# Gated decay-attention layer, memory cross-attention and quantised convolutional feed-forward over 16 groups

A Trainium2 kernel in raw Bass, and a series of changes to it. Each change is traced through the code, then its result is given.

The kernel processes 128 sequences as 16 groups of 8 in a software pipeline: `body(g)` works on group g+1 (projections), g (decay scores and values), g-1 (cross-attention) and g-2 (feed-forward). The sync queue issues the DMAs, PE does matmuls and transposes into PSUM, ACT and DVE evacuate and transform, and Pool does powers and gating. Each `Signal` is a semaphore with a fixed number of increments per group, so a wait is `group * per + events`. Each `Chain` makes an engine wait for its own last increment before a dependent instruction. `iterations` unrolls the first and last bodies and runs the middle ones, two per trip, inside `Fori`.

## The inputs

The reference program's inputs, by name, type and shape:

~~~text
x: float32 [128, 64, 128]
ctx_1024: float32 [128, 64, 128]
mask_Bx1xS2_ik1: int32 [128, 1, 64]
L0_attn_norm_w: float32 [128]
L0_attn_w_in: float32 [4624, 128]
L0_attn_conv_w: float32 [256, 4]
L0_attn_conv_b: float32 [256]
L0_attn_A_log: float32 [16]
L0_attn_dt_bias: float32 [16]
L0_attn_D_skip: float32 [256]
L0_attn_w_out: float32 [128, 256]
L0_attn_w_write: float32 [128, 128]
L0_attn_w_read: float32 [128, 128]
L0_attn_decay: float32 []
L0_xattn_Wq: float32 [128, 128]
L0_xattn_bq: float32 [128]
L0_xattn_Wk: float32 [128, 128]
L0_xattn_bk: float32 [128]
L0_xattn_Wv: float32 [128, 128]
L0_xattn_bv: float32 [128]
L0_xattn_Wo: float32 [128, 128]
L0_xattn_bo: float32 [128]
L0_xattn_g0: float32 [128]
L0_xattn_beta0: float32 [128]
L0_ffn_w1: float32 [512, 128]
L0_ffn_conv_w: float32 [512, 1, 3]
L0_ffn_conv_b: float32 [512]
L0_ffn_w2: float32 [128, 512]
~~~

## The kernel

This version passes the check below. Parts that the changes do not touch are left out, as marked.

~~~python
import concourse.bass as bass
from concourse import mybir
from contextlib import ExitStack
import numpy as np
F32 = mybir.dt.float32
BF16 = mybir.dt.bfloat16
I32 = mybir.dt.int32
ALU = mybir.AluOpType
ACT = mybir.ActivationFunctionType
AX = mybir.AxisListType
D = 128
L = 64
SEQS = 128
GS = 8
T = 4
GT = GS * L
NG = SEQS // GS
H = 16
E = 16
HH = H // 2
JJ = 2
K_CONV = 4
FF = 512
FB = FF // 128
UNITS = GS
HALF = GS // 2
TERM_ROW = 64
CUM_M_ROW = 96
DEC_K = CUM_M_ROW + HH
MASKED = -1.0e30
LOOP_FROM, LOOP_TO = 3, 13
V_MOVES = H
MAGIC = 12582912.0
LN_EPS = 1e-5
RMS_EPS = 1e-6
class Signal:
    def __init__(self, sem, per_group):
        self.sem, self.per = sem, per_group
    def wait(self, eng, group, events):
        if isinstance(group, int) and (group >= NG or self.per * group + events <= 0):
            return
        eng.wait_ge(self.sem, group * self.per + events)
    def value(self, eng, group, events):
        if isinstance(group, int):
            return group * self.per + events
        return eng.snap(group * self.per + events)
    def wait_value(self, eng, value):
        if not isinstance(value, int) or value > 0:
            eng.wait_ge(self.sem, value)
class Chain:
    def __init__(self, sem, per_group):
        self.sem, self.per, self.k = sem, per_group, 0
    def link(self, eng, group, ins):
        self.k = self.k % self.per + 1
        ins.then_inc(self.sem, 1)
        eng.wait_ge(self.sem, group * self.per + self.k)
A_XT, A_VAL, A_DT, A_GATE, A_VT, A_USES = 1, 2, 4, 5, 7, 8
C_OUT, C_ST, C_VV, C_K, C_ACC, C_VW, C_X1, C_Q, C_SC, C_EW, C_O, C_XQ = range(1, 13)
C_USES = C_XQ
D_H, D_U, D_QT, D_Y, D_USES = 1, (5, 6, 9, 11), (7, 8, 12, 13), (10, 14), 14
def active(group):
    return not isinstance(group, int) or 0 <= group < NG
def build(nc, x, ctx_t, mask, norm_w, wb, wc, w_val, w_gate, w_dt, conv_w, conv_b, d_skip, a_log, dt_bias,
          w_out, w_write, w_read, decay, wq, bq, wk, bk, wv_t, bv, wo, bo, g0, beta0,
          w1_t, f_conv_w, f_conv_b, w2_t, ident, dec_lhs, dec_rhs, scan_keep, mem_exp, mem_mask, out):
    ctx = ExitStack()
    with ctx:
        def sb(name, shape, dt=F32):
            return ctx.enter_context(nc.sbuf_tensor(name, shape, dt))
        def pb(name):
            return ctx.enter_context(nc.psum_tensor(name, [128, 512], F32))
        def sem(name):
            return ctx.enter_context(nc.semaphore(name))
        id_f = sb("id_f", [128, 128])
        id_b = sb("id_b", [128, 128], BF16)
        G = sb("G", [128, H, 128])
# ... lines 77 to 121 left out
        P = sb("P", [128, 2, H, HALF * L])
# ... lines 123 to 125 left out
        ML = sb("ML", [128, 2, 512])
        yd = sb("yd", [128, JJ, HALF * L])
        Yg = sb("Yg", [128, JJ, GT])
        x_res = sb("x_res", [128, T, 128])
# ... lines 130 to 134 left out
        SM = sb("SM", [128, T, 128])
# ... lines 136 to 177 left out
        s_pe0 = sem("pe_setup")
        def sig(name, per):
            return Signal(sem(name), per)
        x_loaded = sig("x_loaded", 16)
        ms_ready = sig("ms_ready", 1)
        rstd_ready = sig("rstd_ready", 1)
        xs_ready = sig("xs_ready", 1)
        a_mm = sig("a_mm", A_USES)
        a_read = sig("a_read", A_USES)
        conv_base = sig("conv_base", JJ)
        val_tanh = sig("val_tanh", JJ)
# ... lines 189 to 192 left out
        ln_ready = sig("ln_ready", 1)
        cum_ready = sig("cum_ready", 1)
        dec_loaded = [sig(f"dec_loaded{i}", 16 * (H + 2)) for i in range(2)]
        p_mm = sig("p_mm", H)
        p_copied = sig("p_copied", H)
        dec_mm = sig("dec_mm", UNITS)
        L_ready = sig("L_ready", UNITS)
        m_mm = sig("m_mm", UNITS)
        ML_ready = sig("ML_ready", UNITS)
        y_mm = sig("y_mm", UNITS)
        yd_ready = sig("yd_ready", 2)
        Yg_ready = sig("Yg_ready", 2)
        res_loaded = sig("res_loaded", 16)
        ctx_loaded = sig("ctx_loaded", 16)
        m_loaded = sig("m_loaded", 32)
        m01_ready = sig("m01_ready", 1)
        c_mm = sig("c_mm", C_USES)
        c_read = sig("c_read", C_USES)
        ve_ready = sig("ve_ready", 3)
        rs_ready = sig("rs_ready", 3)
        x1_ready = sig("x1_ready", 1)
        x1b_ready = sig("x1b_ready", 1)
        sc_ready = sig("sc_ready", 1)
        ew_ready = sig("ew_ready", 1)
        sum_ready = sig("sum_ready", 1)
        og_ready = sig("og_ready", 1)
        x2_ready = sig("x2_ready", 1)
        xq_ready = sig("xq_ready", 1)
        d_mm = sig("d_mm", D_USES)
        d_read = sig("d_read", D_USES)
        f_base = sig("f_base", FB)
        f_tanh = sig("f_tanh", FB)
        u_ready = sig("u_ready", FB)
        us_ready = sig("us_ready", T)
        qi_ready = sig("qi_ready", T)
        ve3_ready = sig("ve3_ready", 1)
        rs3_ready = sig("rs3_ready", 1)
        x3_ready = sig("x3_ready", 1)
        stored = sig("stored", 16)
        ch_z = Chain(sem("ch_z"), 3)
        ch_a = Chain(sem("ch_a"), 6)
        ch_c = Chain(sem("ch_c"), 18)
        ch_d = Chain(sem("ch_d"), 20)
        ch_exp = Chain(sem("ch_exp"), 1)
        wb_s = P[:, 0, 0:8, :].rearrange("p a b -> p (a b)").rearrange("p (h d) -> p h d", d=128)
        wc_s = P[:, 1, 0:8, :].rearrange("p a b -> p (a b)").rearrange("p (h d) -> p h d", d=128)
        w_write_s, w_read_s, wvt_s, wo_s = (u[:, 0, 128 * k:128 * k + 128] for k in range(4))
        bv_s, decay_s, a_log_s = u[:, 1, 0:1], u[:, 1, 1:2], u[0:H, 1, 2:3]
        w2_f = u[:, 2, :]
        ones, bv_cols, mem_exp_s, mem_mask_s = (u[:, 3, 128 * k:128 * k + 128] for k in range(4))
        w_mean, w_scale, w2_dequant, ln1p, log_gamma, e_decay = (
            ws[:, 0:2], ws[:, 2:4], ws[:, 4:5], ws[:, 5:6], ws[:, 6:7], ws[:, 7:8])
        def rows(ap, n=128):
            return bass.AP(ap.tensor, ap.offset, [[0, n], [1, ap.shape[0]]])
        loads = [
            (wb_s, wb), (wc_s, wc), (id_f[:, :], ident), (nw[:, :], norm_w), (a_log_s, a_log),
            (decay_s, rows(decay)), (mem_exp_s, mem_exp), (mem_mask_s, mem_mask),
            (w_write_s, w_write), (w_read_s, w_read), (wvt_s, wv_t), (wo_s, wo), (bv_s, bv),
            (w1[:, :], w1_t), (w2_f, w2_t), (wval[:, :, :], w_val),
            (wgate[:, :, :], w_gate), (wdt[:, :], w_dt), (cw[:, :, :], conv_w), (cb[:, :], conv_b),
            (dsk[:, :], d_skip), (dtb[:, :], dt_bias), (keep[:, :], scan_keep),
            (wout[:, :, :], w_out), (wq_s[:, :], wq), (wk_s[:, :], wk),
            (bq_s[:, :], bq), (bk_s[:, :], bk), (bo_b[:, :], rows(bo)),
            (g0_b[:, :], rows(g0)), (beta_b[:, :], rows(beta0)),
            (fcw[:, :, :], f_conv_w), (fcb[:, :], f_conv_b),
        ]
        for s in range(GS):
            loads.append((decL[0:DEC_K, s, :], dec_lhs))
            loads.append((decR[0:DEC_K, s, :], dec_rhs))
        ALL_LOADED = 16 * len(loads)
        POOL_ZEROED, ACT_SETUP, PE_SETUP, DVE_SETUP = 5, 8, 5, 22
        block = ctx.enter_context(nc.Block())
        def iterations(eng, body):
            for g in range(-1, LOOP_FROM):
                body(g, g % 2)
            with eng.Fori(0, LOOP_TO - LOOP_FROM - 1, 2) as i:
                for k in range(2):
                    body(i + (LOOP_FROM + k), (LOOP_FROM + k) % 2)
            for g in range(LOOP_TO, NG + 2):
                body(g, g % 2)
        def flat(ap):
            return ap.rearrange("p a b -> p (a b)")
        def seqs(ap):
            return ap.rearrange("p (s l) -> p s l", l=L)
        def tiles(ap):
            return ap.rearrange("p (t d) -> p t d", d=128)
        def each_tile(row):
            return row.unsqueeze(1).broadcast_to([128, T, 128])
        @block.sync
        def _(sp):
            def load_x(n):
                if active(n):
                    xs_ready.wait(sp, n - 1, 1)
                    sp.dma_start(x_in[:, :, :], x[n]).then_inc(x_loaded.sem, 16)
            def load_c(c):
                if active(c):
                    m01_ready.wait(sp, c - 1, 1)
                    for s in range(2):
                        row = mask[c, s].unsqueeze(0).broadcast_to([64, T, L])
                        sp.dma_start(m_in[64 * s:64 * s + 64, :, :], row).then_inc(m_loaded.sem, 16)
                    c_read.wait(sp, c - 1, C_ACC)
                    sp.dma_start(x_res[:, :, :], x[c]).then_inc(res_loaded.sem, 16)
                    c_mm.wait(sp, c - 1, C_VW)
                    sp.dma_start(ctxT[:, :], ctx_t[c]).then_inc(ctx_loaded.sem, 16)
            def move_v(n, par):
                if active(n):
                    transposed = a_mm.value(sp, n - 1, A_USES)
                    vT_ready.wait(sp, n, JJ)
                    a_mm.wait_value(sp, transposed)
                    for jj in range(JJ):
                        for q in range(4):
                            for h2 in range(2):
                                hh = 4 * jj + q
                                sp.dma_start(v_nat[E * hh:E * hh + E, :, h2, :],
                                             seqs(vT[par][32 * q + E * h2:32 * q + E * h2 + E, jj, :]))\
                                  .then_inc(v_nat_ready.sem, 16)
            def place_decay(n, half):
                if active(n):
                    if half == 0:
                        cum_ready.wait(sp, n, 1)
                    else:
                        dec_mm.wait(sp, n - 1, UNITS)
                    mine = slice(HALF * half, HALF * half + HALF)
                    for h in range(H):
                        lo = (h % HH) * L
                        sp.dma_start(decR[TERM_ROW + h:TERM_ROW + h + 1, mine, lo:lo + L],
                                     cum[h:h + 1, mine, :]).then_inc(dec_loaded[half].sem, 16)
                    for h2 in range(2):
                        sp.dma_start(decL[CUM_M_ROW:CUM_M_ROW + HH, mine, h2 * L:h2 * L + L],
                                     cum[h2 * HH:h2 * HH + HH, mine, :])\
                          .then_inc(dec_loaded[half].sem, 16)
            def store(d):
                if active(d):
                    x3_ready.wait(sp, d, 1)
                    sp.dma_start(out[d], x3[:, :, :]).then_inc(stored.sem, 16)
            for dst, src in loads:
                sp.dma_start(dst, src).then_inc(s_w, 16)
            load_x(0)
            def body(g, par):
                place_decay(g, 1)
                load_x(g + 2)
                move_v(g + 1, 1 - par)
                load_c(g)
                place_decay(g + 1, 0)
                store(g - 2)
            iterations(sp, body)
            stored.wait(sp, NG - 1, 16)
        @block.gpsimd
        def _(pool):
# ... lines 342 to 347 left out
            def z_pow(n):
                if active(n):
                    ms_ready.wait(pool, n, 1)
                    pool.tensor_tensor(rstd_a[:, :], ms_a[:, :], half_pow[:, :], ALU.pow)\
                        .then_inc(rstd_ready.sem, 1)
            def gate_y(g, par, half):
                if active(g):
                    yd_ready.wait(pool, g, half + 1)
                    a_read.wait(pool, g, A_GATE + 1)
                    c_mm.wait(pool, g - 1, C_OUT)
                    lo = half * HALF * L
                    pool.tensor_tensor(Yg[:, :, lo:lo + HALF * L], yd[:, :, :],
                                       gT[par][:, :, lo:lo + HALF * L], ALU.mult)\
                        .then_inc(Yg_ready.sem, 1)
            def c_pow(c, k):
                ve_ready.wait(pool, c, k)
                pool.tensor_tensor(rs_c[:, :], ve_c[:, :], half_pow[:, :], ALU.pow)\
                    .then_inc(rs_ready.sem, 1)
            def c_x1b(c):
                x1_ready.wait(pool, c, 1)
                pool.tensor_tensor(r1[:, :, :], x1[:, :, :], each_tile(beta_b[:, :]), ALU.add)\
                    .then_inc(x1b_ready.sem, 1)
            def d_pow(d):
                if active(d):
                    ve3_ready.wait(pool, d, 1)
                    pool.tensor_tensor(rs_d[:, :], ve_d[:, :], half_pow[:, :], ALU.pow)\
                        .then_inc(rs3_ready.sem, 1)
            pool.wait_ge(s_w, ALL_LOADED)
            z_pow(0)
            def body(g, par):
                gate_y(g - 1, 1 - par, 1)
                if active(g - 1):
                    c_pow(g - 1, 1)
                    c_x1b(g - 1)
                gate_y(g, par, 0)
                if active(g - 1):
                    c_pow(g - 1, 2)
                    c_pow(g - 1, 3)
                d_pow(g - 2)
                z_pow(g + 2)
            iterations(pool, body)
        @block.scalar
        def _(act):
# ... lines 391 to 402 left out
            def copy_p(n, half, pair):
                if not active(n):
                    return
                k = HH * half + pair
                p_mm.wait(act, n, k + 1)
                if pair == 0:
                    m_mm.wait(act, n - 1, HALF * (half + 1))
                act.activation(flat(P[:, half, 2 * pair:2 * pair + 2, :]), pP[k % 2][:, :], ACT.Copy)\
                   .then_inc(p_copied.sem, 1)
            def decay_exp(g, s):
                dec_mm.wait(act, g, s + 1)
                ML_ready.wait(act, g, s - 1)
                act.activation(Lm[:, s % 2, :], pDec[:, :], ACT.Exp).then_inc(L_ready.sem, 1)
            def conv_bias(n, jj):
                a_mm.wait(act, n, A_VAL + jj)
                vT_ready.wait(act, n, jj)
                act.activation(conv[:, :, :], seqs(pA[:, :]), ACT.Identity,
                               bias=cb[:, jj:jj + 1], scale=cw[:, jj, K_CONV - 1:K_CONV])\
                   .then_inc(conv_base.sem, 1)
            def value_tanh(n, jj):
                a_read.wait(act, n, A_VAL + jj)
                if jj == 0:
                    a_read.wait(act, n - 1, A_GATE + 1)
                act.activation(th_a[:, :], flat(conv[:, :, :]), ACT.Tanh, scale=0.5)\
                   .then_inc(val_tanh.sem, 1)
            def softplus_log(n):
                na_ready.wait(act, n, 1)
                cum_ready.wait(act, n - 1, 1)
                ch_exp.link(act, n, act.activation(na_dt[:, :], na_dt[:, :], ACT.Exp))
                act.activation(sp_dt[:, :], na_dt[:, :], ACT.Ln, bias=1.0).then_inc(ln_ready.sem, 1)
            def gate_tanh_step(n, jj):
                a_mm.wait(act, n, A_GATE + jj)
                if jj == 0:
                    vT_ready.wait(act, n, JJ)
                act.activation(th_a[:, :], pA[:, :], ACT.Tanh, scale=0.5).then_inc(gate_tanh.sem, 1)
            def place_v(n, par, half):
                a_mm.wait(act, n, A_VT + half)
                y_mm.wait(act, n - 2, UNITS)
                for h2 in range(2):
                    rows_h2 = slice(64 * h2, 64 * h2 + 64)
# ... lines 443 to 446 left out
            def ffn_bias(d, c):
                d_mm.wait(act, d, D_H + c)
                u_ready.wait(act, d, c)
                act.activation(fa[:, :, :], seqs(pD[:, :]), ACT.Identity,
                               bias=fcb[:, c:c + 1], scale=fcw[:, c, 1:2]).then_inc(f_base.sem, 1)
            def ffn_tanh(d, c):
                d_read.wait(act, d, D_H + c)
                act.activation(fth[:, :], flat(fa[:, :, :]), ACT.Tanh, scale=0.5).then_inc(f_tanh.sem, 1)
            def quant_hidden(d, t):
                us_ready.wait(act, d, t + 1)
                if t >= 2:
                    qi_ready.wait(act, d, t - 1)
                act.activation(qa[:, t % 2, :], pD[:, :], ACT.Copy, scale=us[:, t:t + 1], bias=MAGIC)\
                   .then_inc(d_read.sem, 1)
            def copy_qT(d, t):
                d_mm.wait(act, d, D_QT[t])
                if t >= 2:
                    d_mm.wait(act, d, D_Y[0])
                act.activation(flat(qiT[:, t % 2, :, :]), pD[:, 0:256].bitcast(BF16), ACT.Copy)\
                   .then_inc(d_read.sem, 1)
            def copy_c(c, use, dst, src, func=ACT.Copy, **kw):
                c_mm.wait(act, c, use)
                act.activation(dst, src, func, **kw).then_inc(c_read.sem, 1)
            def attention_exp(c):
                sc_ready.wait(act, c, 1)
                c_mm.wait(act, c - 1, C_EW)
                for s in range(2):
                    mine = slice(64 * s, 64 * s + 64)
                    last = act.activation(ew[mine, :, mine], sc[mine, :, :], ACT.Exp)
                last.then_inc(ew_ready.sem, 1)
            def body(g, par):
                n, c, d = g + 1, g - 1, g - 2
                A, B, C, Df = active(n), active(g), active(c), active(d)
                for s in range(UNITS):
# ... lines 481 to 540 left out
                    if Df and s < 2:
                        ffn_tanh(d, 2 * s + 1)
            iterations(act, body)
        @block.vector
        def _(dve):
            dve.wait_ge(s_w, ALL_LOADED)
            done = [0]
            def step0(ins):
                done[0] += 1
                ins.then_inc(s_dve0, 1)
                dve.wait_ge(s_dve0, done[0])
# ... lines 552 to 573 left out
            step0(dve.tensor_scalar(w2_dequant, ws[:, 1:2], 1.0 / 127.0, None, ALU.mult))
            assert done[0] == DVE_SETUP, done[0]
            dve.wait_ge(s_pool0, POOL_ZEROED)
            def stats(chain, group, src, st, mv):
                for t in range(T):
                    last = dve.bn_stats(st[:, t, :], src[:, t, :])
                chain.link(dve, group, last)
                dve.memset(pad[:, :], 0.0)
                for t in range(T):
                    last = dve.bn_aggr(mv[:, t, :], st[:, t, :])
                chain.link(dve, group, last)
            def normalise(dst, src, mv, rs):
                for t in range(T):
                    last = dve.tensor_scalar(dst[:, t, :], src[:, t, :], mv[:, t, 0:1], rs[:, t:t + 1],
                                             ALU.subtract, ALU.mult)
                return last
            def rms_scale(n):
                if not active(n):
                    return
                x_loaded.wait(dve, n, 16)
                stats(ch_z, n, x_in, st_a, mv_a)
                ch_z.link(dve, n, dve.tensor_tensor(ms_a[:, :], mv_a[:, :, 0], mv_a[:, :, 0], ALU.mult))
                dve.scalar_tensor_tensor(ms_a[:, :], ms_a[:, :], RMS_EPS, mv_a[:, :, 1], ALU.add, ALU.add)\
                   .then_inc(ms_ready.sem, 1)
                rstd_ready.wait(dve, n, 1)
                a_mm.wait(dve, n - 1, A_XT)
                for t in range(T):
                    last = dve.tensor_scalar(xs[:, t, :], x_in[:, t, :], rstd_a[:, t:t + 1], None, ALU.mult)
                last.then_inc(xs_ready.sem, 1)
            def norm_weight(n, par):
                a_mm.wait(dve, n, A_XT)
                m_mm.wait(dve, n - 2, UNITS)
                dve.tensor_scalar(flat(xnT[par][:, :, :]), pA[:, :], nw[:, 0:1], None, ALU.mult)\
                   .then_inc(a_read.sem, 1)
            def conv_taps(n, jj):
                conv_base.wait(dve, n, jj + 1)
                for back in range(1, K_CONV):
                    late = conv[:, :, back:]
                    ins = dve.scalar_tensor_tensor(
                        late, seqs(pA[:, :])[:, :, 0:L - back],
                        cw[:, jj, K_CONV - 1 - back:K_CONV - back], late, ALU.mult, ALU.add)
                    if back < K_CONV - 1:
                        ch_a.link(dve, n, ins)
                ins.then_inc(a_read.sem, 1)
            def value_silu(n, par, jj):
                val_tanh.wait(dve, n, jj + 1)
                v_nat_ready.wait(dve, n - 2, 16 * V_MOVES)
                dve.scalar_tensor_tensor(vT[par][:, jj, :], th_a[:, :], 1.0, flat(conv[:, :, :]),
                                         ALU.add, ALU.mult).then_inc(vT_ready.sem, 1)
            def softplus_arg(n):
                a_mm.wait(dve, n, A_DT)
                dve.tensor_scalar(z_dt[:, :], pA[0:H, :], dtb[:, 0:1], None, ALU.add).then_inc(a_read.sem, 1)
                a_read.wait(dve, n, A_DT)
                dve.scalar_tensor_tensor(na_dt[:, :], z_dt[:, :], -1.0, z_dt[:, :], ALU.mult, ALU.min)\
                   .then_inc(na_ready.sem, 1)
            def cumulate(n):
                ln_ready.wait(dve, n, 1)
                ch_a.link(dve, n, dve.scalar_tensor_tensor(z_dt[:, :], z_dt[:, :], 0.0, sp_dt[:, :],
                                                           ALU.max, ALU.add))
                ch_a.link(dve, n, dve.tensor_tensor_scan(sp_dt[:, :], keep[:, :], z_dt[:, :], 0.0,
                                                         ALU.mult, ALU.add))
                dec_mm.wait(dve, n - 1, HALF)
                dec_loaded[1].wait(dve, n - 1, 16 * (H + 2))
                dec_loaded[0].wait(dve, n - 1, 16 * (H + 2))
                dve.tensor_scalar(flat(cum[:, :, :]), sp_dt[:, :], neg_a[:, 0:1], None, ALU.mult)\
                   .then_inc(cum_ready.sem, 1)
            def gate_silu(n, par, jj):
                gate_tanh.wait(dve, n, jj + 1)
                Yg_ready.wait(dve, n - 2, 2)
                dve.scalar_tensor_tensor(gT[par][:, jj, :], th_a[:, :], 1.0, pA[:, :], ALU.add, ALU.mult)\
                   .then_inc(a_read.sem, 1)
            def decayed(g, s):
                m_mm.wait(dve, g, s + 1)
                L_ready.wait(dve, g, s + 1)
                y_mm.wait(dve, g, s - 1)
                dve.tensor_tensor(ML[:, s % 2, :], pM[:, :], Lm[:, s % 2, :], ALU.mult)\
                   .then_inc(ML_ready.sem, 1)
            def add_skip(g, par, half):
                if not active(g):
                    return
                y_mm.wait(dve, g, HALF * (half + 1))
                Yg_ready.wait(dve, g, half)
                w = HALF * L
                for jj in range(JJ):
                    last = dve.scalar_tensor_tensor(yd[:, jj, :], vT[par][:, jj, w * half:w * half + w],
                                                    dsk[:, jj:jj + 1], pY[:, w * jj:w * jj + w],
                                                    ALU.mult, ALU.add)
                last.then_inc(yd_ready.sem, 1)
            def mask_values(c):
                m_loaded.wait(dve, c, 32)
                dve.tensor_scalar(m01[:, :, :], m_in[:, :, :], 0.0, None, ALU.not_equal)
                dve.tensor_scalar(mneg[:, :, :], m_in[:, :, :], 0.0, -1.0e9, ALU.is_equal, ALU.mult)\
                   .then_inc(m01_ready.sem, 1)
            def memory_decay(c):
                c_mm.wait(dve, c, C_ST)
                dve.tensor_tensor(SM[:, :, :], tiles(pC[:, :]), each_tile(mem[:, :]), ALU.mult)\
                   .then_inc(c_read.sem, 1)
            def first_norm(c):
# ... lines 672 to 675 left out
                c_read.wait(dve, c, C_ACC)
                stats(ch_c, c, r1, st_c, mv_c)
                dve.tensor_scalar(ve_c[:, :], mv_c[:, :, 1], LN_EPS, None, ALU.add).then_inc(ve_ready.sem, 1)
                rs_ready.wait(dve, c, 1)
                normalise(x1, r1, mv_c, rs_c).then_inc(x1_ready.sem, 1)
            def scale_q(c):
                c_mm.wait(dve, c, C_Q)
                dve.tensor_scalar(qT[:, :], pC[:, :], bq_s[:, 0:1], float(D) ** -0.5, ALU.add, ALU.mult)\
                   .then_inc(c_read.sem, 1)
            def mask_scores(c):
# ... lines 686 to 688 left out
                c_read.wait(dve, c, C_SC)
                ch_c.link(dve, c, dve.tensor_tensor(flat(sc[:, :, :]), flat(sc[:, :, :]), flat(mneg[:, :, :]),
                                                    ALU.add))
                ch_c.link(dve, c, dve.tensor_reduce(mx[:, :], sc[:, :, :], AX.X, ALU.max))
                dve.tensor_tensor(sc[:, :, :], sc[:, :, :], mx[:, :].unsqueeze(2).broadcast_to([128, T, L]),
                                  ALU.subtract).then_inc(sc_ready.sem, 1)
            def softmax_sum(c):
                ew_ready.wait(dve, c, 1)
                ch_c.link(dve, c, dve.tensor_reduce(sw[:, :], ew[:, :, :], AX.X, ALU.add))
                ch_c.link(dve, c, dve.reciprocal(sw[:, :], sw[:, :]))
            def second_norms(c, par):
                c_mm.wait(dve, c, C_O)
# ... lines 701 to 704 left out
                c_read.wait(dve, c, C_O)
                stats(ch_c, c, o, st_c, mv_c)
                dve.tensor_scalar(ve_c[:, :], mv_c[:, :, 1], LN_EPS, None, ALU.add).then_inc(ve_ready.sem, 1)
                rs_ready.wait(dve, c, 2)
                ch_c.link(dve, c, normalise(o, o, mv_c, rs_c))
                ch_c.link(dve, c, dve.tensor_tensor(o[:, :, :], o[:, :, :], each_tile(g0_b[:, :]), ALU.mult))
                x1b_ready.wait(dve, c, 1)
                ch_c.link(dve, c, dve.tensor_tensor(o[:, :, :], o[:, :, :], r1[:, :, :], ALU.add))
                stats(ch_c, c, o, st_c, mv_c)
                dve.tensor_scalar(ve_c[:, :], mv_c[:, :, 1], LN_EPS, None, ALU.add).then_inc(ve_ready.sem, 1)
                rs_ready.wait(dve, c, 3)
                ch_c.link(dve, c, normalise(x2[par], o, mv_c, rs_c))
            def quantise(c, par):
                ch_c.link(dve, c, dve.tensor_reduce(am[:, :], x2[par][:, :, :], AX.X, ALU.max,
                                                    apply_absolute_value=True))
                ch_c.link(dve, c, dve.tensor_scalar(am[:, :], am[:, :], 1e-5, 1.0 / 127.0, ALU.max, ALU.mult))
                ch_c.link(dve, c, dve.reciprocal(qs[:, :], am[:, :]))
                for t in range(T):
                    last = dve.tensor_scalar(o[:, t, :], x2[par][:, t, :], qs[:, t:t + 1], MAGIC,
                                             ALU.mult, ALU.add)
                ch_c.link(dve, c, last)
                for t in range(T):
                    last = dve.tensor_scalar(o[:, t, :], o[:, t, :], MAGIC, am[:, t:t + 1],
                                             ALU.subtract, ALU.mult)
                last.then_inc(xq_ready.sem, 1)
            def ffn_taps(d, c):
                f_base.wait(dve, d, c + 1)
                h = seqs(pD[:, :])
                ch_d.link(dve, d, dve.scalar_tensor_tensor(fa[:, :, 1:], h[:, :, 0:L - 1], fcw[:, c, 0:1],
                                                           fa[:, :, 1:], ALU.mult, ALU.add))
                dve.scalar_tensor_tensor(fa[:, :, 0:L - 1], h[:, :, 1:], fcw[:, c, 2:3],
                                         fa[:, :, 0:L - 1], ALU.mult, ALU.add).then_inc(d_read.sem, 1)
            def ffn_silu(d, c):
                f_tanh.wait(dve, d, c + 1)
                d_mm.wait(dve, d - 1, D_USES)
                dve.scalar_tensor_tensor(u[:, c, :], fth[:, :], 1.0, flat(fa[:, :, :]), ALU.add, ALU.mult)\
                   .then_inc(u_ready.sem, 1)
            def hidden_scale(d, t):
                d_mm.wait(dve, d, D_U[t])
                ch_d.link(dve, d, dve.tensor_reduce(um[:, t:t + 1], pD[:, :], AX.X, ALU.max,
                                                    apply_absolute_value=True))
                ch_d.link(dve, d, dve.tensor_scalar(ud[:, t:t + 1], um[:, t:t + 1], 0.5, 1e-5, ALU.mult, ALU.max))
                ch_d.link(dve, d, dve.tensor_scalar(um[:, t:t + 1], ud[:, t:t + 1], 2.0 / 127.0, None, ALU.mult))
                dve.reciprocal(us[:, t:t + 1], um[:, t:t + 1]).then_inc(us_ready.sem, 1)
            def hidden_int(d, t):
                d_read.wait(dve, d, D_U[t])
                if t >= 2:
                    d_mm.wait(dve, d, D_QT[t - 2])
                dve.tensor_scalar(qi[:, t % 2, :], qa[:, t % 2, :], MAGIC, None, ALU.subtract)\
                   .then_inc(qi_ready.sem, 1)
# ... lines 755 to 770 left out
            rms_scale(0)
            def body(g, par):
                n, c, d = g + 1, g - 1, g - 2
                A, B, C, Df = active(n), active(g), active(c), active(d)
# ... lines 775 to 840 left out
        def _(pe):
# ... lines 842 to 858 left out
            def a_turn(n, use):
                a_read.wait(pe, n, use - 1)
            def c_turn(c, use):
                c_read.wait(pe, c, use - 1)
            def d_turn(d, use):
                d_read.wait(pe, d, use - 1)
# ... lines 865 to 879 left out
            def decay(g, s):
                dec_loaded[s // HALF].wait(pe, g, 16 * (H + 2))
                L_ready.wait(pe, g, s)
                pe.matmul(pDec[:, :], decL[0:DEC_K, s, :], decR[0:DEC_K, s, :], start=True, stop=True)\
                  .then_inc(dec_mm.sem, 1)
            def scores(g, par, s):
                if s % HALF == 0:
                    p_copied.wait(pe, g, HH * (s // HALF + 1))
                ML_ready.wait(pe, g, s)
                l0 = (s % HALF) * L
# ... lines 890 to 893 left out
            def head_values(g, par, s):
# ... lines 895 to 897 left out
                if s % HALF == 0:
                    a_read.wait(pe, g, A_VT + s // HALF)
                    yd_ready.wait(pe, g, s // HALF)
                for hh in range(HH):
                    jj, q = hh // 4, hh % 4
# ... lines 903 to 906 left out
            def transpose4(bank, src, ident_t):
                for t in range(T):
                    last = pe.transpose(bank[:, 128 * t:128 * t + 128], src[:, t, :], ident_t)
                return last
            def x_transposed(n):
                xs_ready.wait(pe, n, 1)
                a_turn(n, A_XT)
                transpose4(pA, xs, id_f[:, :]).then_inc(a_mm.sem, 1)
            def project(n, par, use, lhs, out_ap):
                a_turn(n, use)
                pe.matmul(out_ap, lhs, flat(xnT[par][:, :, :]), start=True, stop=True).then_inc(a_mm.sem, 1)
            def v_transposed(n, half):
                v_nat_ready.wait(pe, n, 16 * V_MOVES)
                a_turn(n, A_VT + half)
                for k in range(HALF):
                    s = HALF * half + k
                    last = pe.transpose(pA[:, 128 * k:128 * k + 128], flat(v_nat[:, s, :, :]), id_f[:, :])
                last.then_inc(a_mm.sem, 1)
            def output_projection(c):
                Yg_ready.wait(pe, c, 2)
                c_turn(c, C_OUT)
                pe.matmul(pC[:, :], wout[:, 0, :], Yg[:, 0, :], start=True, stop=False)
                pe.matmul(pC[:, :], wout[:, 1, :], Yg[:, 1, :], start=False, stop=True).then_inc(c_mm.sem, 1)
            def out_tile(t, later=0):
                return outT[:, 128 * t + later:128 * t + 128 + later]
            def bank(b, t):
                return b[:, 128 * t:128 * t + 128]
            def memory_scores(c):
                c_turn(c, C_ST)
                for t in range(T):
                    last = pe.matmul(bank(pC, t), out_tile(t), out_tile(t), start=True, stop=True)
                last.then_inc(c_mm.sem, 1)
            def memory_values(c):
                c_turn(c, C_VV)
                for t in range(T):
                    last = pe.matmul(bank(pC, t), out_tile(t, 1), wmem[:, :], start=True, stop=True)
                last.then_inc(c_mm.sem, 1)
            def keys(c):
                ctx_loaded.wait(pe, c, 16)
                c_turn(c, C_K)
                pe.matmul(pC[:, :], wk_s[:, :], ctxT[:, :], start=True, stop=True).then_inc(c_mm.sem, 1)
            def memory_read(c):
                c_turn(c, C_ACC)
                for t in range(T):
                    pe.matmul(bank(pC, t), out_tile(t), id_f[:, :], start=True, stop=False)
                    last = pe.matmul(bank(pC, t), SM[:, t, :], vv[:, t, :], start=False, stop=True)
                last.then_inc(c_mm.sem, 1)
            def context_values(c):
                c_turn(c, C_VW)
                for t in range(T):
                    last = pe.matmul(bank(pC, t), ctxT[:, 128 * t:128 * t + 128], wvo[:, :],
                                     start=True, stop=True)
                last.then_inc(c_mm.sem, 1)
            def x1_transposed(c):
                x1_ready.wait(pe, c, 1)
                c_turn(c, C_X1)
                transpose4(pC, x1, id_f[:, :]).then_inc(c_mm.sem, 1)
            def queries(c):
                c_turn(c, C_Q)
                pe.matmul(pC[:, :], wq_s[:, :], x1T[:, :], start=True, stop=True).then_inc(c_mm.sem, 1)
# ... lines 967 to 973 left out
            def weights_transposed(c):
                ew_ready.wait(pe, c, 1)
                c_turn(c, C_EW)
                transpose4(pC, ew, id_f[:, :]).then_inc(c_mm.sem, 1)
            def attend(c):
                c_turn(c, C_O)
                for t in range(T):
                    last = pe.matmul(bank(pC, t), ewT[:, t, :], vw[:, t, :], start=True, stop=True)
                last.then_inc(c_mm.sem, 1)
            def quantised_transposed(c):
                xq_ready.wait(pe, c, 1)
                c_turn(c, C_XQ)
                transpose4(pC, o, id_f[:, :]).then_inc(c_mm.sem, 1)
            def ffn_up(d, c):
                if c == 0:
                    c_read.wait(pe, d, C_XQ)
                d_turn(d, D_H + c)
                pe.matmul(pD[:, :], w1[:, 128 * c:128 * c + 128], xqT[:, :], start=True, stop=True)\
                  .then_inc(d_mm.sem, 1)
            def hidden_transposed(d, t):
                u_ready.wait(pe, d, FB)
                d_turn(d, D_U[t])
                for c in range(FB):
                    last = pe.transpose(bank(pD, c), u[:, c, 128 * t:128 * t + 128], id_f[:, :])
                last.then_inc(d_mm.sem, 1)
# ... lines 999 to 1005 left out
            def ffn_down(d, pair):
# ... lines 1007 to 1012 left out
                last.then_inc(d_mm.sem, 1)
            def body(g, par):
                n, c, d = g + 1, g - 1, g - 2
                A, B, C, Df = active(n), active(g), active(c), active(d)
                for s in range(UNITS):
                    pn, pp, half, pair = ((g, par, 1, 2 * s) if s < HALF else
                                          (n, 1 - par, 0, 2 * (s - HALF)))
                    if B:
                        decay(g, s)
# ... lines 1022 to 1036 left out
                    if s == 0:
                        head_values(c, 1 - par, UNITS - 1)
                    else:
                        head_values(g, par, s - 1)
                    if A:
# ... lines 1042 to 1065 left out
                            ffn_up(d, 2 * s + 1)
                        if s == 2:
                            hidden_transposed(d, 0)
                        if s == 3:
                            ints_transposed(d, 0)
                        if s == 4:
                            hidden_transposed(d, 2)
                        if s == 5:
                            hidden_transposed(d, 3)
                        if s == 6:
                            ints_transposed(d, 3)
                    if C:
                        if s == 0:
                            output_projection(c)
                        if s == 1:
                            memory_values(c)
                        if s == 2:
                            memory_read(c)
                        if s == 3:
                            x1_transposed(c)
                        if s == 4:
                            attention_scores(c)
                        if s == 5:
                            weights_transposed(c)
                        if s == 7:
                            quantised_transposed(c)
            iterations(pe, body)
        for chain in (ch_z, ch_a, ch_c, ch_d, ch_exp):
            assert chain.k == chain.per
def layouts(inp):
    a = {k: np.asarray(v) for k, v in inp.items()}
    pre, xat, ffn = "L0_attn_", "L0_xattn_", "L0_ffn_"
    def col(v):
        return v.reshape(-1, 1)
    def channels(w):
        w = w.reshape(2, JJ, 4, E, *w.shape[1:])
        return np.moveaxis(w, 1, 3).transpose(1, 0, 2, 3, *range(4, w.ndim)).reshape(128, JJ, *w.shape[4:])
    w_in = a[pre + "w_in"]
    di = H * E
    val, gate = w_in[:di], w_in[di:2 * di]
    b_rows = w_in[2 * di:2 * di + H * 128].reshape(H, 128, D)
    c_rows = w_in[2 * di + H * 128:2 * di + 2 * H * 128].reshape(H, 128, D)
    j, i = np.meshgrid(np.arange(128), np.arange(128), indexing="ij")
    same = (i // L) == (j // L)
    dec_lhs = np.zeros((DEC_K, 128), np.float32)
    dec_rhs = np.zeros((DEC_K, HH, L), np.float32)
    eye = np.eye(L, dtype=np.float32)
    dec_lhs[0:L] = np.concatenate([eye, eye], 1)
    for m in range(L):
        dec_rhs[m, :, :m] = MASKED
    for h2 in range(2):
        dec_lhs[TERM_ROW + HH * h2:TERM_ROW + HH * h2 + HH, L * h2:L * h2 + L] = 1.0
    for hh in range(HH):
        dec_rhs[CUM_M_ROW + hh, hh, :] = -1.0
    keep = np.ones((H, GT), np.float32)
    keep[:, ::L] = 0.0
    return {
        "x": a["x"].reshape(NG, T, 128, D).transpose(0, 2, 1, 3),
        "ctx_t": a["ctx_1024"].reshape(NG, GT, D).transpose(0, 2, 1),
        "mask": a["mask_Bx1xS2_ik1"].reshape(NG, T, 2, L).transpose(0, 2, 1, 3),
        "norm_w": col(a[pre + "norm_w"]),
        "wb": b_rows.transpose(1, 0, 2),
# ... lines 1128 to 1161 left out
def kernel(**inputs):
    import concourse.bacc as _bacc
    from concourse.bass_utils import run_bass_kernel_spmd as _run
    nc = _bacc.Bacc("TRN2", target_bir_lowering=False, num_devices=1)
    arrays, args = {}, {}
    for name, a in layouts(inputs).items():
        a = np.ascontiguousarray(a)
        arrays[f"in_{name}"] = a
        args[name] = nc.dram_tensor(f"in_{name}", a.shape, mybir.dt.from_np(a.dtype), kind="ExternalInput").ap()
    args["out"] = nc.dram_tensor("out_x", (NG, 128, T, D), F32, kind="ExternalOutput").ap()
    build(nc, **args)
    r = _run(nc, [arrays], core_ids=[0])
    y = r.results[0]["out_x"]
    return y.transpose(0, 2, 1, 3).reshape(SEQS, L, D)
~~~

## The check

Each version is built for the chip and then run in the instruction-level simulator with its race detector on. The run must end, and the outputs must be finite and agree with the reference within bounds. A version can fail by a data race (a PSUM bank conflict among them), a semaphore race, a deadlock, NaN or inf, wrong values, a read of memory that it has not written, or a refusal by the build. The simulator fills memory that was never written with NaN and refuses most reads of bytes that still belong to an earlier tile.

## Change 1, to the kernel above

This one passes the check and is taken as given; a later change starts from it.

~~~diff
--- before.py
+++ after.py
@@ -296,9 +296,8 @@
                     sp.dma_start(ctxT[:, :], ctx_t[c]).then_inc(ctx_loaded.sem, 16)
             def move_v(n, par):
                 if active(n):
-                    transposed = a_mm.value(sp, n - 1, A_USES)
                     vT_ready.wait(sp, n, JJ)
-                    a_mm.wait_value(sp, transposed)
+                    a_mm.wait(sp, n - 1, A_USES)
                     for jj in range(JJ):
                         for q in range(4):
                             for h2 in range(2):
~~~

## Change 2, to the kernel above

This one passes the check and is taken as given; a later change starts from it.

~~~diff
--- before.py
+++ after.py
@@ -632,7 +632,6 @@
                                                            ALU.max, ALU.add))
                 ch_a.link(dve, n, dve.tensor_tensor_scan(sp_dt[:, :], keep[:, :], z_dt[:, :], 0.0,
                                                          ALU.mult, ALU.add))
-                dec_mm.wait(dve, n - 1, HALF)
                 dec_loaded[1].wait(dve, n - 1, 16 * (H + 2))
                 dec_loaded[0].wait(dve, n - 1, 16 * (H + 2))
                 dve.tensor_scalar(flat(cum[:, :, :]), sp_dt[:, :], neg_a[:, 0:1], None, ALU.mult)\
~~~

## Change 3, on top of change 2

~~~diff
--- before.py
+++ after.py
@@ -28,7 +28,6 @@
 CUM_M_ROW = 96
 DEC_K = CUM_M_ROW + HH
 MASKED = -1.0e30
-LOOP_FROM, LOOP_TO = 3, 13
 V_MOVES = H
 MAGIC = 12582912.0
 LN_EPS = 1e-5
@@ -231,7 +230,7 @@
         stored = sig("stored", 16)
         ch_z = Chain(sem("ch_z"), 3)
         ch_a = Chain(sem("ch_a"), 6)
-        ch_c = Chain(sem("ch_c"), 18)
+        ch_c = Chain(sem("ch_c"), 16)
         ch_d = Chain(sem("ch_d"), 20)
         ch_exp = Chain(sem("ch_exp"), 1)
         wb_s = P[:, 0, 0:8, :].rearrange("p a b -> p (a b)").rearrange("p (h d) -> p h d", d=128)
@@ -263,12 +262,12 @@
         POOL_ZEROED, ACT_SETUP, PE_SETUP, DVE_SETUP = 5, 8, 5, 22
         block = ctx.enter_context(nc.Block())
         def iterations(eng, body):
-            for g in range(-1, LOOP_FROM):
+            for g in range(-1, 2):
                 body(g, g % 2)
-            with eng.Fori(0, LOOP_TO - LOOP_FROM - 1, 2) as i:
-                for k in range(2):
-                    body(i + (LOOP_FROM + k), (LOOP_FROM + k) % 2)
-            for g in range(LOOP_TO, NG + 2):
+            with eng.Fori(0, NG - 5, 2) as i:
+                for par in range(2):
+                    body(i + (2 + par), par)
+            for g in range(NG - 2, NG + 2):
                 body(g, g % 2)
         def flat(ap):
             return ap.rearrange("p a b -> p (a b)")
@@ -308,10 +307,9 @@
                                   .then_inc(v_nat_ready.sem, 16)
             def place_decay(n, half):
                 if active(n):
-                    if half == 0:
-                        cum_ready.wait(sp, n, 1)
-                    else:
-                        dec_mm.wait(sp, n - 1, UNITS)
+                    read = dec_mm.value(sp, n - 1, HALF * (half + 1))
+                    cum_ready.wait(sp, n, 1)
+                    dec_mm.wait_value(sp, read)
                     mine = slice(HALF * half, HALF * half + HALF)
                     for h in range(H):
                         lo = (h % HH) * L
@@ -1089,8 +1087,6 @@
                         if s == 7:
                             quantised_transposed(c)
             iterations(pe, body)
-        for chain in (ch_z, ch_a, ch_c, ch_d, ch_exp):
-            assert chain.k == chain.per
 def layouts(inp):
     a = {k: np.asarray(v) for k, v in inp.items()}
     pre, xat, ffn = "L0_attn_", "L0_xattn_", "L0_ffn_"
~~~

The change moves the Fori bounds in iterations, makes place_decay wait on both cum_ready and dec_mm, sets ch_c's per-group count to 16 and drops the closing chain assertions. Two things are to be checked: whether place_decay writes each half of decL and decR only after the previous group's decay matmuls have read it, and whether every ch_c link waits for its own increment.

`decay(g, s)` reads `decL[0:DEC_K, s, :]` and `decR[0:DEC_K, s, :]` and adds one to `dec_mm`, eight per group. `place_decay(n, half)` now waits for 8(n-1) + 4(half+1): 8n-4 before it writes slots 0 to 3, and 8n before slots 4 to 7. For n = 0 these are -4 and 0, and `wait_value` skips them, as no earlier group exists. Each half is written after the previous group's reads of it.

`ch_c` is linked 18 times per group: six in three `stats` calls, two in `mask_scores`, two in `softmax_sum`, four more in `second_norms`, four in `quantise`. `quantise` reads the `x2[par]` of link 14, so its links are 15 to 18, and `dve.reciprocal(qs[:, :], am[:, :])` is the 17th. With 16, `self.k % self.per + 1` gives 1 there, and group 0 waits for 1 while the count is already 16.

The next `tensor_scalar` takes `qs[:, t:t + 1]` as its scalar with nothing ordering it behind the reciprocal. The Trainium skill's page "VectorE: DVE Perf Modes" says that such a scalar is read stale without a semaphore. Link 18 likewise waits for 2, but comes one step later.

Verdict: it fails with a data race.

Result: the version failed with a data race.

~~~text
RaceCondition: Single-core race (core 0)
READ(qs) without proper synchronization with prior op WRITE(qs) which is DVE instruction #199, but this READ is only synchronized with DVE instructions through #198.
Prior Instruction I-2317 : DVE Reciprocal wait:S[ch_c]>=16 out=[dt.float32@qs_set:[[4, 128], [1, 4]]] in=[dt.float32@am_set:[[4, 128], [1, 4]]]  update:S[ch_c]++1
Current Instruction I-2319 : DVE TensorScalarPtr wait:S[ch_c]>=1 out=[dt.float32@o_set:[[512, 128], [1, 128]]] in=[dt.float32@x2_0_set:[[512, 128], [1, 128]], dt.float32@qs_set:[[4, 128], [1, 1]], 12582912] op0=AluOpType.mult reverse0=False op1=AluOpType.add reverse1=False apply_transpose=False is_tensor_scalar_addr=False is_scalar_tensor_tensor=False is_tensor_tensor_scan=False negate_second_output=False 
~~~

## Change 4, on top of change 1

~~~diff
--- before.py
+++ after.py
@@ -28,7 +28,6 @@
 CUM_M_ROW = 96
 DEC_K = CUM_M_ROW + HH
 MASKED = -1.0e30
-LOOP_FROM, LOOP_TO = 3, 13
 V_MOVES = H
 MAGIC = 12582912.0
 LN_EPS = 1e-5
@@ -40,13 +39,6 @@
         if isinstance(group, int) and (group >= NG or self.per * group + events <= 0):
             return
         eng.wait_ge(self.sem, group * self.per + events)
-    def value(self, eng, group, events):
-        if isinstance(group, int):
-            return group * self.per + events
-        return eng.snap(group * self.per + events)
-    def wait_value(self, eng, value):
-        if not isinstance(value, int) or value > 0:
-            eng.wait_ge(self.sem, value)
 class Chain:
     def __init__(self, sem, per_group):
         self.sem, self.per, self.k = sem, per_group, 0
@@ -263,12 +255,12 @@
         POOL_ZEROED, ACT_SETUP, PE_SETUP, DVE_SETUP = 5, 8, 5, 22
         block = ctx.enter_context(nc.Block())
         def iterations(eng, body):
-            for g in range(-1, LOOP_FROM):
+            for g in range(-1, 2):
                 body(g, g % 2)
-            with eng.Fori(0, LOOP_TO - LOOP_FROM - 1, 2) as i:
-                for k in range(2):
-                    body(i + (LOOP_FROM + k), (LOOP_FROM + k) % 2)
-            for g in range(LOOP_TO, NG + 2):
+            with eng.Fori(0, NG - 5, 2) as i:
+                for par in range(2):
+                    body(i + (2 + par), par)
+            for g in range(NG - 2, NG + 2):
                 body(g, g % 2)
         def flat(ap):
             return ap.rearrange("p a b -> p (a b)")
@@ -307,10 +299,11 @@
                                   .then_inc(v_nat_ready.sem, 16)
             def place_decay(n, half):
                 if active(n):
-                    if half == 0:
-                        cum_ready.wait(sp, n, 1)
-                    else:
-                        dec_mm.wait(sp, n - 1, UNITS)
+                    read = n * UNITS + HALF * (half + 1) - UNITS
+                    read = read if isinstance(n, int) else sp.snap(read)
+                    cum_ready.wait(sp, n, 1)
+                    if not isinstance(n, int) or read > 0:
+                        sp.wait_ge(dec_mm.sem, read)
                     mine = slice(HALF * half, HALF * half + HALF)
                     for h in range(H):
                         lo = (h % HH) * L
@@ -631,7 +624,6 @@
                                                            ALU.max, ALU.add))
                 ch_a.link(dve, n, dve.tensor_tensor_scan(sp_dt[:, :], keep[:, :], z_dt[:, :], 0.0,
                                                          ALU.mult, ALU.add))
-                dec_mm.wait(dve, n - 1, HALF)
                 dec_loaded[1].wait(dve, n - 1, 16 * (H + 2))
                 dec_loaded[0].wait(dve, n - 1, 16 * (H + 2))
                 dve.tensor_scalar(flat(cum[:, :, :]), sp_dt[:, :], neg_a[:, 0:1], None, ALU.mult)\
@@ -1089,8 +1081,6 @@
                         if s == 7:
                             quantised_transposed(c)
             iterations(pe, body)
-        for chain in (ch_z, ch_a, ch_c, ch_d, ch_exp):
-            assert chain.k == chain.per
 def layouts(inp):
     a = {k: np.asarray(v) for k, v in inp.items()}
     pre, xat, ffn = "L0_attn_", "L0_xattn_", "L0_ffn_"
~~~

The change moves the Fori bounds, gives place_decay an inline dec_mm threshold beside cum_ready, and removes cumulate's dec_mm wait, the value helpers and the chain assertions. Two things are to be checked: whether iterations runs every group once with matching parity and valid wait thresholds, and whether place_decay's threshold covers all earlier decay reads of the half of decL and decR it overwrites.

The unrolled head runs g = -1, 0, 1. `Fori(0, NG - 5, 2)` gives i = 0, 2, ..., 10, so the loop runs g = 2 to 13, and the tail runs 14 to 17. Since i is even, i+2 gets parity 0 and i+3 parity 1. In the loop `active` is always true: the smallest group is d = g-2 = 0 and the largest is `load_x(g + 2)` = 15, both real. `d_mm.wait(dve, d - 1, D_USES)` gives -14 + 14 = 0 at d = 0, which is met at once. Every g runs once with its own parity.

`decay(g, s)` reads slot s and adds one to `dec_mm`, eight per group. `read` is 8n-4 for half 0, which covers s = 0 to 3 of group n-1, and 8n for half 1, which covers all eight. At n = 0 the values are -4 and 0 and the wait is skipped, with no earlier reader.

The wait dropped from `cumulate` leaves `cum` guarded by both `dec_loaded` waits: 18 DMAs per half, 16*18 = 288 each, complete before it is rewritten. `move_v` already uses `a_mm.wait`, so it needs neither deleted helper.

Verdict: it passes the check.

Result: the version passed the check.

## Change 5, on top of change 4

~~~diff
--- before.py
+++ after.py
@@ -39,6 +39,13 @@
         if isinstance(group, int) and (group >= NG or self.per * group + events <= 0):
             return
         eng.wait_ge(self.sem, group * self.per + events)
+    def value(self, eng, group, events):
+        if isinstance(group, int):
+            return group * self.per + events
+        return eng.snap(group * self.per + events)
+    def wait_value(self, eng, value):
+        if not isinstance(value, int) or value > 0:
+            eng.wait_ge(self.sem, value)
 class Chain:
     def __init__(self, sem, per_group):
         self.sem, self.per, self.k = sem, per_group, 0
@@ -223,7 +230,7 @@
         stored = sig("stored", 16)
         ch_z = Chain(sem("ch_z"), 3)
         ch_a = Chain(sem("ch_a"), 6)
-        ch_c = Chain(sem("ch_c"), 18)
+        ch_c = Chain(sem("ch_c"), 16)
         ch_d = Chain(sem("ch_d"), 20)
         ch_exp = Chain(sem("ch_exp"), 1)
         wb_s = P[:, 0, 0:8, :].rearrange("p a b -> p (a b)").rearrange("p (h d) -> p h d", d=128)
@@ -288,8 +295,9 @@
                     sp.dma_start(ctxT[:, :], ctx_t[c]).then_inc(ctx_loaded.sem, 16)
             def move_v(n, par):
                 if active(n):
+                    transposed = a_mm.value(sp, n - 1, A_USES)
                     vT_ready.wait(sp, n, JJ)
-                    a_mm.wait(sp, n - 1, A_USES)
+                    a_mm.wait_value(sp, transposed)
                     for jj in range(JJ):
                         for q in range(4):
                             for h2 in range(2):
@@ -299,11 +307,9 @@
                                   .then_inc(v_nat_ready.sem, 16)
             def place_decay(n, half):
                 if active(n):
-                    read = n * UNITS + HALF * (half + 1) - UNITS
-                    read = read if isinstance(n, int) else sp.snap(read)
+                    read = dec_mm.value(sp, n - 1, HALF * (half + 1))
                     cum_ready.wait(sp, n, 1)
-                    if not isinstance(n, int) or read > 0:
-                        sp.wait_ge(dec_mm.sem, read)
+                    dec_mm.wait_value(sp, read)
                     mine = slice(HALF * half, HALF * half + HALF)
                     for h in range(H):
                         lo = (h % HH) * L
@@ -624,6 +630,7 @@
                                                            ALU.max, ALU.add))
                 ch_a.link(dve, n, dve.tensor_tensor_scan(sp_dt[:, :], keep[:, :], z_dt[:, :], 0.0,
                                                          ALU.mult, ALU.add))
+                dec_mm.wait(dve, n - 1, HALF)
                 dec_loaded[1].wait(dve, n - 1, 16 * (H + 2))
                 dec_loaded[0].wait(dve, n - 1, 16 * (H + 2))
                 dve.tensor_scalar(flat(cum[:, :, :]), sp_dt[:, :], neg_a[:, 0:1], None, ALU.mult)\
~~~

The change restores the Signal value helpers and uses them in move_v and place_decay, puts cumulate's dec_mm wait back, and sets ch_c's per-group count to 16. Two things are to be checked: whether every ch_c link waits for the increment of the instruction just issued, and whether place_decay's dec_mm value covers the previous group's reads of the half of decL and decR being overwritten.

`Chain.link` computes `self.k % self.per + 1`, increments once and waits for `group * self.per + self.k`. The links on `ch_c` in one group are 18: three `stats` calls give six, `mask_scores` two, `softmax_sum` two, `second_norms` four of its own and `quantise` four. `quantise` consumes `x2[par]`, written at link 14, so it holds links 15 to 18. Link 16 in group 0 waits for 16. Link 17, on `dve.reciprocal(qs[:, :], am[:, :])`, wraps to k = 1 and waits for 1, already passed.

The following `tensor_scalar` reads `qs[:, t:t + 1]` while the reciprocal may still be in flight. The Trainium skill's page "VectorE: DVE Perf Modes" says that queue order does not make such a same-engine read safe. Link 18 waits for 2, so the second loop's reads of `o` are unguarded too, one step later.

`dec_mm.value(sp, n - 1, HALF * (half + 1))` is 8n-4 or 8n, with eight increments per group, so slots 0 to 3 and 4 to 7 are each rewritten after their reads. That place holds; the unordered read of `qs` stays.

Verdict: it fails with a data race.

Result: the version failed with a data race.

~~~text
RaceCondition: Single-core race (core 0)
READ(qs) without proper synchronization with prior op WRITE(qs) which is DVE instruction #199, but this READ is only synchronized with DVE instructions through #198.
Prior Instruction I-2319 : DVE Reciprocal wait:S[ch_c]>=16 out=[dt.float32@qs_set:[[4, 128], [1, 4]]] in=[dt.float32@am_set:[[4, 128], [1, 4]]]  update:S[ch_c]++1
Current Instruction I-2321 : DVE TensorScalarPtr wait:S[ch_c]>=1 out=[dt.float32@o_set:[[512, 128], [1, 128]]] in=[dt.float32@x2_0_set:[[512, 128], [1, 128]], dt.float32@qs_set:[[4, 128], [1, 1]], 12582912] op0=AluOpType.mult reverse0=False op1=AluOpType.add reverse1=False apply_transpose=False is_tensor_scalar_addr=False is_scalar_tensor_tensor=False is_tensor_tensor_scan=False negate_second_output=False 
~~~

## Change 6, to the kernel above

~~~diff
--- before.py
+++ after.py
@@ -28,7 +28,6 @@
 CUM_M_ROW = 96
 DEC_K = CUM_M_ROW + HH
 MASKED = -1.0e30
-LOOP_FROM, LOOP_TO = 3, 13
 V_MOVES = H
 MAGIC = 12582912.0
 LN_EPS = 1e-5
@@ -231,7 +230,7 @@
         stored = sig("stored", 16)
         ch_z = Chain(sem("ch_z"), 3)
         ch_a = Chain(sem("ch_a"), 6)
-        ch_c = Chain(sem("ch_c"), 18)
+        ch_c = Chain(sem("ch_c"), 16)
         ch_d = Chain(sem("ch_d"), 20)
         ch_exp = Chain(sem("ch_exp"), 1)
         wb_s = P[:, 0, 0:8, :].rearrange("p a b -> p (a b)").rearrange("p (h d) -> p h d", d=128)
@@ -263,12 +262,12 @@
         POOL_ZEROED, ACT_SETUP, PE_SETUP, DVE_SETUP = 5, 8, 5, 22
         block = ctx.enter_context(nc.Block())
         def iterations(eng, body):
-            for g in range(-1, LOOP_FROM):
+            for g in range(-1, 2):
                 body(g, g % 2)
-            with eng.Fori(0, LOOP_TO - LOOP_FROM - 1, 2) as i:
-                for k in range(2):
-                    body(i + (LOOP_FROM + k), (LOOP_FROM + k) % 2)
-            for g in range(LOOP_TO, NG + 2):
+            with eng.Fori(0, NG - 5, 2) as i:
+                for par in range(2):
+                    body(i + (2 + par), par)
+            for g in range(NG - 2, NG + 2):
                 body(g, g % 2)
         def flat(ap):
             return ap.rearrange("p a b -> p (a b)")
@@ -1090,8 +1089,6 @@
                         if s == 7:
                             quantised_transposed(c)
             iterations(pe, body)
-        for chain in (ch_z, ch_a, ch_c, ch_d, ch_exp):
-            assert chain.k == chain.per
 def layouts(inp):
     a = {k: np.asarray(v) for k, v in inp.items()}
     pre, xat, ffn = "L0_attn_", "L0_xattn_", "L0_ffn_"
~~~

The change runs groups 2 to NG - 3 inside Fori, sets ch_c's per-group count to 16, and removes LOOP_FROM, LOOP_TO and the closing chain assertions. Two things are to be checked: whether iterations runs every group once with its own parity and valid wait thresholds, and whether the ch_c count matches the links made per group so each link waits for its own instruction.

The head runs g = -1, 0, 1. `Fori(0, NG - 5, 2)` has i = 0 to 10 in steps of 2, six trips, which cover g = 2 to 13, and the tail covers 14 to 17. i is even, so `i + (2 + par)` has parity `par`. Inside the loop d = g-2 starts at 0, where `d_mm.wait(dve, d - 1, D_USES)` waits for 0, and `load_x(g + 2)` ends at 15, below `NG` = 16. The bounds hold.

The `ch_c` links of one group are six from three `stats` calls, two in `mask_scores`, two in `softmax_sum`, four in `second_norms` itself and four in `quantise`: 18 increments against a count of 16. `quantise` works on the `x2[par]` that link 14 wrote, so the reduction and scaling of `am` are links 15 and 16, and the reciprocal into `qs` is link 17. There k returns to 1, and in group 0 the wait is for 1 with the semaphore already at 16.

Nothing then separates the write of `qs` from the next `tensor_scalar`, whose scalar is `qs[:, t:t + 1]`; DVE queue order alone does not make that read see the new value. Link 18, waiting for 2, fails to guard `o` one step later.

Verdict: it fails with a data race.

Result: the version failed with a data race.

~~~text
RaceCondition: Single-core race (core 0)
READ(qs) without proper synchronization with prior op WRITE(qs) which is DVE instruction #199, but this READ is only synchronized with DVE instructions through #198.
Prior Instruction I-2304 : DVE Reciprocal wait:S[ch_c]>=16 out=[dt.float32@qs_set:[[4, 128], [1, 4]]] in=[dt.float32@am_set:[[4, 128], [1, 4]]]  update:S[ch_c]++1
Current Instruction I-2306 : DVE TensorScalarPtr wait:S[ch_c]>=1 out=[dt.float32@o_set:[[512, 128], [1, 128]]] in=[dt.float32@x2_0_set:[[512, 128], [1, 128]], dt.float32@qs_set:[[4, 128], [1, 1]], 12582912] op0=AluOpType.mult reverse0=False op1=AluOpType.add reverse1=False apply_transpose=False is_tensor_scalar_addr=False is_scalar_tensor_tensor=False is_tensor_tensor_scan=False negate_second_output=False 
~~~
